# A change to a kernel

A Trainium2 kernel in raw Bass. Each change is traced through the code before it is run; then its result is given, and at the end why.

## The inputs

From the reference program:

~~~python
kernel_name = 'mk_conv_seq_d2_conv_nchw256_r2_6fe9de'
~~~

The reference program's inputs, by name, type and shape:

~~~text
x: float32 [8, 128, 32, 32]
L0_conv_norm_w: float32 [128]
L0_conv_norm_b: float32 [128]
L0_conv_wq: float32 [128, 128]
L0_conv_bq: float32 [128]
L0_conv_wk: float32 [128, 128]
L0_conv_bk: float32 [128]
L0_conv_wv: float32 [128, 128]
L0_conv_bv: float32 [128]
L0_conv_wp: float32 [128, 128]
L0_conv_bp: float32 [128]
L1_conv_w1: float32 [49, 32]
L1_conv_b1: float32 [32]
L1_conv_w2: float32 [32, 3]
L1_conv_b2: float32 [3]
L1_conv_wr: float32 [128, 128]
~~~

## The kernel

This version passes the check below. Parts that the changes do not touch are left out, as marked.

~~~python
from contextlib import ExitStack
import numpy as np
import concourse.bass as bass
from concourse import mybir
F32 = mybir.dt.float32
F32R = mybir.dt.float32r
ALU = mybir.AluOpType
ACT = mybir.ActivationFunctionType
AX = mybir.AxisListType
B, C, SIDE = 8, 128, 32
N = SIDE * SIDE
P = 128
HALF = 512
TILES = N // P
GROUPS = 16
GN_EPS = 1e-6
SCALE = float(C) ** -0.5
# ... lines 18 to 64 left out
def shape_tables():
# ... lines 66 to 74 left out
    for a in range(-r, r + 1):
# ... lines 76 to 79 left out
        o.append(z.T @ (dft.conj().T @ wrapped @ dft) @ z)
# ... lines 81 to 102 left out
    for c in range(2):
        for hl in range(16):
            for a in range(NZ):
                for q in range(NZ):
                    v = z[16 * c + hl, a]
                    syn[hl * NZ + q, T_PR + c * P + a * NZ + q] = v
                    for half in (0, LO):
                        syn[half + a * NZ + q, T_EX + c * CH + hl * NZ + q] = -v
    for third in (0, K_MID, K_LO):
        syn[third:third + NF, T_COS:T_COS + N] = \
# ... lines 113 to 126 left out
    for i, (a, b) in enumerate(taps):
# ... lines 128 to 137 left out
def attention_filter_kernel(nc, x, norm_w, norm_b, wq, bq, wk, bk, wv, bv, wp, bp, w1, b1, w2, b2,
                            wr, xt, ana, syn, gam, misc, out):
    x_v = x.rearrange("b c h w -> b c (h w)")
    out_v = out.rearrange("b c h w -> c b (h w)")
    with ExitStack() as ctx:
        def sb(name, shape, dt=F32):
            return ctx.enter_context(nc.sbuf_tensor(name, shape, dt))
        def sem(name):
            return ctx.enter_context(nc.semaphore(name))
        X = sb("X", [P, B * N])
        T = sb("T", [P, N])
        XTF = sb("XTF", [P, N])
        HNH, HNL = sb("HNH", [P, N], F32R), sb("HNL", [P, N], F32R)
        QH, QL = sb("QH", [P, N], F32R), sb("QL", [P, N], F32R)
        KH, KL = sb("KH", [P, N], F32R), sb("KL", [P, N], F32R)
        VH, VL = sb("VH", [P, TILES, P], F32R), sb("VL", [P, TILES, P], F32R)
        E = sb("E", [P, 4 * N])
        ETH = sb("ETH", [P, 2 * TILES * HALF], F32R)
        ETL = sb("ETL", [P, 2 * TILES * HALF], F32R)
        XTH, XTL = sb("XTH", [P, TILES, P], F32R), sb("XTL", [P, TILES, P], F32R)
        R = sb("R", [P, B * UR])
        ANH, ANL = sb("ANH", [P, UW], F32R), sb("ANL", [P, UW], F32R)
        MISC = sb("MISC", [P, M_END])
        WRAW = E[:, 0:5 * P].rearrange("p (i c) -> p i c", i=5)
        WT = E[:, 5 * P:9 * P].rearrange("p (i c) -> p i c", i=4)
        WPT = E[:, 9 * P:10 * P]
        WH, WL = sb("WH", [P, 4, P], F32R), sb("WL", [P, 4, P], F32R)
        VEC = sb("VEC", [P, 6])
# ... lines 166 to 171 stand in the diff
        GA, GB = sb("GA", [P, 1]), sb("GB", [P, 1])
        GAO = sb("GAO", [P, 1])
        MINUS_HALF, ONE = sb("MINUS_HALF", [P, 1]), sb("ONE", [P, 1])
        UNUSED = sb("UNUSED", [P, 1])
        NMX, RS, RI = sb("NMX", [P, 2]), sb("RS", [P, 4]), sb("RI", [P, 4])
        W1, B1, W2 = sb("W1", [NK, HID]), sb("B1", [HID, 1]), sb("W2", [HID, 3])
        B2 = sb("B2", [NK, 3])
        C25, W1S, HIDV = sb("C25", [NF, B]), sb("W1S", [NF, HID]), sb("HIDV", [HID, B])
        ML = sb("ML", [NK, ML_END, B])
        FR = R[:, :].rearrange("p (b u) -> p b u", b=B)[:, :, UO + 2 * CH:UO + UA]
        K = sb("K", [NK, B])
        K3 = sb("K3", [K_ROWS, 2 * B], F32R)
        PS = ctx.enter_context(nc.psum_tensor("PS", [P, 8 * HALF], F32))
        eye = MISC[:, M_EYE:M_EYE + P]
        avg = MISC[:, M_AVG:M_AVG + P]
        QI, KI, VI, RI_ = 0, 1, 2, 3
        def s_bank(t):
            return PS[:, (t % 2) * N:(t % 2 + 1) * N]
        def bank(i, n=HALF, parts=P):
            return PS[0:parts, i * HALF:i * HALF + n]
# ... lines 192 to 197 stand in the diff
        def carve(n):
            a = at[0]
            at[0] += n
            return ETH[:, a:a + n], ETL[:, a:a + n]
# ... lines 202 to 205 left out
        VTH, VTL = carve(4 * P)
        GH, GL = carve(4 * CH)
        ZH, ZL = carve(N)
        KB = carve(P)[0]
# ... lines 210 to 215 stand in the diff
        G3S = T[0:NK, 7 * P:8 * P]
        GC = T[0:CH, 5 * P:5 * P + B * 4 * NZ]
# ... lines 218 to 224 stand in the diff
            p_s v_mx a_exp v_ri g_scl p_tr a_hi v_lo
            p_pv v_x1 g_x1 p_xt a_xh v_xl p_u a_ur
            v_m2 a_mag p_c25 v_c25 p_hid v_hid p_par v_ml v_n2 a_nr a_lam v_ex a_ex p_sum v_k
            p_k3 a_k3 v_k3 g_g3z a_gam g_gam p_g v_g a_sh v_syl
# ... lines 229 to 232 left out
        def passes(hi1, lo1, hi2, lo2):
            return ((hi1, hi2), (hi1, lo2), (lo1, hi2))
# ... lines 235 to 249 left out
        def is_later(n):
            return not isinstance(n, int) or n > 0
        @block.sync
        def _(sp):
# ... lines 254 to 256 left out
            sp.wait_ge(s["d_vec"], 16 * 6)
# ... lines 258 to 264 left out
            for b in range(1, B):
                sp.dma_start(X[:, b * N:(b + 1) * N], x_v[b]).then_inc(s["d_xs"], 16)
# ... lines 267 to 277 left out
            with sp.Fori(0, B - 1) as b:
                sp.wait_ge(s["v_o"], 2 * b + 2)
                sp.dma_start(out_v[:, bass.ds(b, 1), :], X[:, bass.ds(b * N, N)])\
                    .then_inc(s["d_out"], 16)
            for h in range(2):
                half = slice(h * HALF, (h + 1) * HALF)
                sp.wait_ge(s["v_o"], 2 * (B - 1) + h + 1)
                sp.dma_start(out_v[:, B - 1, half], X[:, (B - 1) * N + h * HALF:][:, 0:HALF])\
# ... lines 286 to 288 left out
        def _(pe):
            def mm(o, a, b_, start, stop):
                return pe.matmul(o, a, b_, start=start, stop=stop)
            pe.wait_ge(s["d_misc"], 16)
            def group_norm_mean(n, bk_):
                pe.wait_ge(s["v_st"], 3 * n + 3)
                mm(bank(bk_)[:, GN1_AT:GN1_AT + 1], avg, MV[:, 0:1], True, True)\
                    .then_inc(s["p_gn1"], 1)
            def group_norm_variance(n, bk_):
                pe.wait_ge(s["v_gn"], 6 * n + 2)
                mm(bank(bk_)[:, GN2_AT:GN2_AT + 1], avg, GD[:], True, True).then_inc(s["p_gn2"], 1)
            group_norm_mean(0, PV_BANK)
            pe.wait_ge(s["d_w"], 16 * 3)
            pe.wait_ge(s["d_w2"], 16 * 2)
            for slot, i in enumerate((0, 1, 3, 4)):
                ins = pe.transpose(bank(MISC_BANK)[:, slot * P:(slot + 1) * P], WRAW[:, i, :], eye)
            ins.then_inc(s["p_wt"], 1)
            group_norm_variance(0, PV_BANK)
            pe.wait_ge(s["v_wpt"], 1)
            pe.wait_ge(s["v_gn"], 3)
            pe.wait_ge(s["d_vec"], 16 * 6)
            mm(bank(PV_BANK)[:, 0:P], WRAW[:, 2, :], WPT, True, True)
# ... lines 311 to 323 stand in the diff
                                                      HNH[:, h * HALF:(h + 1) * HALF],
# ... lines 325 to 337 stand in the diff
                                 r[:, h * HALF:(h + 1) * HALF], n == 0, n == 2)
                ins.then_inc(s["p_s"], 1)
            def transposes(b, t):
                pe.wait_ge(s["g_scl"], TILES * b + t + 1)
                for k in range(2):
                    if is_later(b) or t > 0:
                        pe.wait_ge(s["v_lo"], 2 * (TILES * b + t) + k - 1)
                    for j in range(4):
                        c0 = (t % 4) * N + (4 * k + j) * P
                        ins = pe.transpose(bank(ET_BANK + k)[:, j * P:(j + 1) * P],
                                           E[:, c0:c0 + P], eye)
                    ins.then_inc(s["p_tr"], 1)
            def values(b, h, c, pv=PV_BANK):
                if c == 0:
                    pe.wait_ge(s["v_lo"], 16 * b + 8 * h + 8)
                    if pv == PV_BANK and (is_later(b) or h > 0):
# ... lines 354 to 358 left out
                for j in (2 * c, 2 * c + 1):
                    e0 = (h * TILES + j) * HALF
                    for n, (a, r) in enumerate(passes(VH[:, j, :], VL[:, j, :],
                                                      ETH[:, e0:e0 + HALF], ETL[:, e0:e0 + HALF])):
                        ins = mm(bank(pv), a, r, j == 0 and n == 0, j == TILES - 1 and n == 2)
# ... lines 364 to 367 left out
            def out_project(p, h, nxt):
                pe.wait_ge(s["v_ol"], 2 * p + h + 1)
                if h == 0:
                    if is_later(p):
                        pe.wait_ge(s["a_ur"], p + 1)
                else:
                    pe.wait_ge(s["v_xl"], 2 * p + 1)
                    if nxt:
                        pe.wait_ge(s["v_gn"], 6 * p + 15)
                d_ = slice(h * HALF, (h + 1) * HALF)
                for n, (a, r) in enumerate(passes(WH[:, VI, :], WL[:, VI, :],
                                                  HNH[:, d_], HNL[:, d_])):
                    ins = mm(bank(MISC_BANK), a, r, n == 0, n == 2)
                ins.then_inc(s["p_op"], 1)
            def x1_transposes(p, h):
                pe.wait_ge(s["v_x1"], 2 * p + h + 1)
                for j in range(4):
                    c0 = h * HALF + j * P
                    ins = pe.transpose(bank(MISC_BANK)[:, j * P:(j + 1) * P], T[:, c0:c0 + P], eye)
                ins.then_inc(s["p_xt"], 1)
            def features(t, o):
                start, width, at = ana_cols(t)
                cols = slice(start, start + width)
                for n, (a, r) in enumerate(passes(XTH[:, t, :], XTL[:, t, :],
# ... lines 392 to 395 left out
            def analysis(p):
                pe.wait_ge(s["v_xl"], 2 * p + 2)
                pe.wait_ge(s["g_al"], 1)
# ... lines 399 to 401 left out
            def rt(n):
                pe.wait_ge(s["g_rst"], 2 * n + 2)
                if is_later(n):
# ... lines 405 to 407 left out
                for i, c in enumerate((1, 2, 3, 0)):
# ... lines 409 to 411 left out
            def r3(n, after_mix=True):
# ... lines 413 to 417 left out
                for c in range(2):
                    w = slice(T_PR + c * P, T_PR + (c + 1) * P)
                    d_ = slice((2 + c) * P, (3 + c) * P)
                    for a, r in passes(SYH[0:CH, w], SYL[0:CH, w], RTH[0:CH, d_], RTL[0:CH, d_]):
                        ins = mm(bank(5)[:, 0:P], a, r, m == 0, m == 5)
                        m += 1
                ins.then_inc(s["p_r3"], 1)
            def v3(n):
                pe.wait_ge(s["a_r3"], n + 1)
                pe.wait_ge(s["v_g3s"], n + 1)
                mm(bank(5)[:, P:2 * P], G3S, R3S, True, True).then_inc(s["p_v3"], 1)
            def vt(n):
                pe.wait_ge(s["v_gl"], n + 1)
                for i in range(4):
                    d_ = slice(i * P, (i + 1) * P)
                    g = slice(i * CH, (i + 1) * CH)
                    jobs = list(passes(GH[0:CH, g], GL[0:CH, g], RTH[0:CH, d_], RTL[0:CH, d_]))
                    if i >= 2:
                        if i == 2:
                            pe.wait_ge(s["v_v3l"], n + 1)
                        w = slice(T_EX + (i - 2) * CH, T_EX + (i - 1) * CH)
                        jobs += [(SYH[:, w], V3), (SYL[0:NK, w], V3[0:NK, :])]
                    for m, (a, r) in enumerate(jobs):
                        ins = mm(bank(6)[0:CH, d_], a, r, m == 0, m == len(jobs) - 1)
                ins.then_inc(s["p_vt"], 1)
            def khat(n, h):
# ... lines 444 to 446 left out
                if is_later(n):
                    pe.wait_ge(s["a_kh2"], 2 * n + h - 1)
                w = slice(T_COS + h * HALF, T_COS + (h + 1) * HALF)
                mm(bank(2 + h), KB[0:K_ROWS, :], SYH[0:K_ROWS, w], True, True)\
                    .then_inc(s["p_kh"], 1)
            def z(b, h):
                pe.wait_ge(s["v_vtl"], b + 1)
                jobs = []
                d_ = slice((2 + h) * P, (3 + h) * P)
                for a, r in passes(VTH[0:CH, d_], VTL[0:CH, d_], SYH[0:CH, T_U2:T_U2 + HALF],
                                   SYL[0:CH, T_U2:T_U2 + HALF]):
                    jobs.append((bank(h), a, r))
                w = slice(T_U1 + h * 256, T_U1 + (h + 1) * 256)
                grid = bank(h).rearrange("c (h w) -> c h w", w=SIDE)
                for i in range(2):
                    d_ = slice(i * P, (i + 1) * P)
                    for a, r in passes(VTH[0:CH, d_], VTL[0:CH, d_], SYH[0:CH, w], SYL[0:CH, w]):
                        jobs.append((grid[:, :, 16 * i:16 * (i + 1)], a,
                                     r.rearrange("c (h w) -> c h w", w=16)))
                for m, (o, a, r) in enumerate(jobs):
                    ins = mm(o, a, r, m == 0, m == len(jobs) - 1)
                ins.then_inc(s["p_z"], 1)
            def mix(b, h, last=False):
# ... lines 470 to 473 left out
                if is_later(b):
                    pe.wait_ge(s["v_o"], 2 * b + h - 1)
                d_ = slice(h * HALF, (h + 1) * HALF)
                for m, (a, r) in enumerate(passes(WH[:, RI_, :], WL[:, RI_, :],
                                                  ZH[:, d_], ZL[:, d_])):
                    ins = mm(bank(MIX_BANK[h]), a, r, m == 0, m == 2)
                ins.then_inc(s["p_o"], 1)
# ... lines 481 to 489 stand in the diff
                        values(p, 0, 2)
                    if cur:
                        if t >= 2:
                            pe.wait_ge(s["a_exp"], TILES * b + t - 1)
# ... lines 494 to 504 left out
                            values(p, 1, 1, pv=pv)
                            x1_transposes(p, 0)
                        if t == 4:
                            values(p, 1, 2, pv=pv)
# ... lines 509 to 514 stand in the diff
                    if t == 4:
                        if prev:
                            pe.wait_ge(s["v_xl"], 2 * p + 1)
                        if cur:
# ... lines 519 to 527 left out
                    if t == 6:
                        if prev:
                            out_project(p, 1, nxt)
                        if cur:
                            if not prev:
                                pe.wait_ge(s["v_w1s"], 1)
# ... lines 534 to 539 left out
                        if prev:
                            x1_transposes(p, 1)
                        if cur:
                            values(b, 0, 1)
# ... lines 544 to 549 stand in the diff
                        project(b + 1, KI, "p_k", N)
                    if prev:
                        analysis(p)
                else:
# ... lines 554 to 561 left out
            for b in range(B):
                ins = mm(A[0:NF, b:b + 1], R[:, b * UR + UO + 2 * CH + NF:b * UR + UO + UA],
# ... lines 564 to 566 left out
            mm(D[0:HID, 0:B], W1S[:], C25[:], True, True).then_inc(s["p_hid"], 1)
            pe.wait_ge(s["v_hid"], 1)
            for j in range(3):
                ins = mm(A[0:NK, 32 + j * B:32 + (j + 1) * B],
                         W2[:, j:j + 1].broadcast_to([HID, NK]), HIDV[:], True, True)
            ins.then_inc(s["p_par"], 1)
            def kernel_and_borders():
                pe.wait_ge(s["a_ex"], 1)
                mm(A[0:NK, 64:64 + B], MISC[0:NK, M_ONES:M_ONES + NK], ML[:, ML_K, :], True, True)\
                    .then_inc(s["p_sum"], 1)
                pe.wait_ge(s["v_k"], 1)
                for g, w in enumerate((M_SEL, M_SELT)):
                    ins = mm(A[0:K_ROWS, K3_AT + g * B:K3_AT + (g + 1) * B],
# ... lines 580 to 584 left out
                for i in range(2 * NZ):
                    ins = mm(bank(5)[0:CH, i * 2 * B:(i + 1) * 2 * B],
# ... lines 587 to 589 left out
                for i in range(NK):
                    ins = mm(bank(4)[0:NK, i * B:(i + 1) * B], GAM3R[:, i * NK:(i + 1) * NK],
# ... lines 592 to 601 left out
            def step(i, more):
                z(i, 0)
                if more:
                    r3(i + 1, after_mix=is_later(i))
# ... lines 606 to 611 left out
                mix(i, 0, last=more == 0)
                if more > 1:
                    rt(i + 2)
                mix(i, 1, last=more == 0)
# ... lines 616 to 622 stand in the diff
                act.dma_start(VEC[:, i:i + 1], v.rearrange("(c a) -> c a", a=1))\
                    .then_inc(s["d_vec"], 16)
# ... lines 625 to 634 stand in the diff
            def value_hi(b, k, prev):
                act.wait_ge(s["d_xt"], 16 * b + 16)
                if prev and k == 0:
                    act.wait_ge(s["p_vf"], b)
                if prev and k == 1:
                    act.wait_ge(s["p_pv"], 2 * b)
                act.activation(VH[:, 4 * k:4 * k + 4, :], xt_half(k), ACT.Copy)\
                    .then_inc(s["a_vh"], 1)
            def out_hi(p, h, pv=PV_BANK):
                act.wait_ge(s["p_pv"], 2 * p + h + 1)
# ... lines 645 to 653 stand in the diff
            def project_hi(dst, base, bias, done, out_sem, b):
                for h in range(2):
                    act.wait_ge(s[done], 2 * b + h + 1)
# ... lines 657 to 662 stand in the diff
                               bias=NMX[:, t % 2:t % 2 + 1],
                               accum_out=RS[:, t % 4:t % 4 + 1]).then_inc(s["a_exp"], 1)
            def et_hi(b, t):
                h, i = t // 4, t % 4
                et = ETH[:, :].rearrange("p (h j n) -> p h j n", h=2, j=TILES)
                for k in range(2):
                    act.wait_ge(s["p_tr"], 2 * (TILES * b + t) + k + 1)
                    act.activation(et[:, h, 4 * k:4 * k + 4, i * P:(i + 1) * P],
                                   bank(ET_BANK + k).rearrange("p (j n) -> p j n", j=4),
                                   ACT.Copy).then_inc(s["a_hi"], 1)
            def misc_hi(dst, done, n, out_sem):
                act.wait_ge(s[done], n)
                act.activation(dst, bank(MISC_BANK).rearrange("p (j n) -> p j n", j=4), ACT.Copy)\
                    .then_inc(s[out_sem], 1)
            def k_hi(n):
                if is_later(n):
# ... lines 679 to 681 left out
                act.activation(KB[0:K_ROWS, :], K3[:, bass.ds(n, 1)].bitcast(F32)
                               .broadcast_to([K_ROWS, P]), ACT.Copy).then_inc(s["a_kbh"], 1)
            def g_hi(n):
                act.wait_ge(s["v_gf"], n + 1)
                if is_later(n):
                    act.wait_ge(s["p_vt"], n)
                act.activation(GH[0:CH, :], GF[0:CH, :], ACT.Copy).then_inc(s["a_gh"], 1)
            def khat_copy(n, h):
                act.wait_ge(s["p_kh"], 2 * n + h + 1)
                if is_later(n):
                    act.wait_ge(s["g_kx"], 2 * n + h - 1)
                act.activation(KHAT[:, h * HALF:(h + 1) * HALF], bank(2 + h), ACT.Copy)\
                    .then_inc(s["a_kh2"], 1)
            def copy(dst, src, done, n, out_sem):
                act.wait_ge(s[done], n)
                act.activation(dst, src, ACT.Copy).then_inc(s[out_sem], 1)
            def z_hi(b, h):
                d_ = slice(h * HALF, (h + 1) * HALF)
                copy(ZH[:, d_], ZF[:, d_], "v_z", 2 * b + h + 1, "a_zh")
# ... lines 701 to 707 left out
                copy(VTH[0:CH, :], bank(6, HALF, CH), "p_vt", n + 1, "a_vth")
            def image(b, cur, prev, nxt):
                p = b - 1
                if not cur:
# ... lines 712 to 720 stand in the diff
                        misc_hi(XTH[:, 0:4, :], "p_xt", 2 * p + 1, "a_xh")
                    if cur and t >= 2:
                        et_hi(b, t - 2)
                    if prev and t == 1:
# ... lines 725 to 728 left out
                    if t == 2 and not cur:
                        act.wait_ge(s["d_syn"], 32)
                        act.wait_ge(s["p_pv"], 2 * p + 1)
                        act.activation(SYH[:, 0:T_COS], SYF, ACT.Copy).then_inc(s["a_sh"], 1)
                        act.activation(SYH[:, T_COS:T_END], COSF[:], ACT.Copy)\
# ... lines 734 to 748 left out
                if nxt:
                    project_hi(QH, 0, BQS[:, 0:1], "p_q", "a_qh", b + 1)
                    project_hi(KH, N, VEC[:, 3:4], "p_k", "a_kh", b + 1)
                if prev:
                    act.wait_ge(s["p_u"], p + 1)
                    act.activation(R[:, bass.ds(p * UR, UR)],
                                   bank(MISC_BANK if cur else LAST_U_BANK, UR), ACT.Copy)\
# ... lines 756 to 764 left out
            act.activation(GAMR, GAMS, ACT.Copy).then_inc(s["a_gam"], 1)
            def roots():
# ... lines 767 to 769 left out
                act.activation(GAM3R, GAM3S, ACT.Copy).then_inc(s["a_gam"], 1)
            def first():
                roots()
                act.wait_ge(s["v_ex"], 1)
                act.activation(ML[:, ML_K, :], ML[:, ML_E, :], ACT.Exp, scale=-1.0)\
                    .then_inc(s["a_ex"], 1)
                act.wait_ge(s["p_k3"], 1)
                act.activation(K3[:], bank(6)[0:K_ROWS, K3_AT:K3_AT + 2 * B], ACT.Copy)\
# ... lines 778 to 805 left out
        def _(dve):
            TT, TS, STT = dve.tensor_tensor, dve.tensor_scalar, dve.scalar_tensor_tensor
            def stats(n):
                for h in range(2):
                    dve.bn_stats(STAT[:, 6 * h:6 * h + 6], X[:, bass.ds(n * N + h * HALF, HALF)])\
                        .then_inc(s["v_st"], 1)
                dve.wait_ge(s["v_st"], 3 * n + 2)
            def stats_end():
                dve.bn_aggr(MV[:], STAT[:]).then_inc(s["v_st"], 1)
            def group_norm_a(n, bk_):
                dve.wait_ge(s["p_gn1"], n + 1)
                TT(GM[:], bank(bk_)[:, GN1_AT:GN1_AT + 1], MV[:, 0:1], ALU.subtract)\
                    .then_inc(s["v_gn"], 1)
                dve.wait_ge(s["v_gn"], 6 * n + 1)
                TS(GD[:], GM[:], GM[:, 0:1], MV[:, 1:2], ALU.mult, ALU.add)\
                    .then_inc(s["v_gn"], 1)
            def group_norm_b(n, bk_):
                dve.wait_ge(s["p_gn2"], n + 1)
                TS(GS[:], bank(bk_)[:, GN2_AT:GN2_AT + 1], GN_EPS, None, ALU.add)\
                    .then_inc(s["v_gn"], 1)
            def group_norm_c(n):
                if is_later(n):
                    dve.wait_ge(s["v_gao"], n)
                    dve.wait_ge(s["p_bv"], n)
                dve.wait_ge(s["g_gn"], n + 1)
                TS(GA[:], GD[:], VEC[:, 0:1], None, ALU.mult).then_inc(s["v_gn"], 1)
                dve.wait_ge(s["v_gn"], 6 * n + 4)
                TS(GS[:], GM[:], MV[:, 0:1], GA[:, 0:1], ALU.add, ALU.mult)\
                    .then_inc(s["v_gn"], 1)
                dve.wait_ge(s["v_gn"], 6 * n + 5)
                TS(GB[:], GS[:], -1.0, VEC[:, 1:2], ALU.mult, ALU.add).then_inc(s["v_gn"], 1)
                dve.wait_ge(s["v_gn"], 6 * n + 6)
            def bias_of(n):
# ... lines 839 to 877 stand in the diff
                    dve.wait_ge(s[done], 2 * b + h + 1)
# ... lines 879 to 884 stand in the diff
                    .then_inc(s["v_mx"], 1)
            def row_sum(b, t):
                dve.wait_ge(s["a_exp"], TILES * b + t + 1)
                dve.reciprocal(RI[:, t % 4:t % 4 + 1], RS[:, t % 4:t % 4 + 1])\
                    .then_inc(s["v_ri"], 1)
            def et_lo(b, t):
                h, i = t // 4, t % 4
                etl, eth = (e[:, :].rearrange("p (h j n) -> p h j n", h=2, j=TILES)
                            for e in (ETL, ETH))
                for k in range(2):
                    dve.wait_ge(s["a_hi"], 2 * (TILES * b + t) + k + 1)
                    part = (slice(None), h, slice(4 * k, 4 * k + 4), slice(i * P, (i + 1) * P))
                    TT(etl[part], bank(ET_BANK + k).rearrange("p (j n) -> p j n", j=4),
                       eth[part].bitcast(F32), ALU.subtract).then_inc(s["v_lo"], 1)
            def misc_lo(lo, hi, done, n, out_sem):
                dve.wait_ge(s[done], n)
                TT(lo, bank(MISC_BANK).rearrange("p (j n) -> p j n", j=4), hi.bitcast(F32),
                   ALU.subtract).then_inc(s[out_sem], 1)
            def out_lo(p, h, pv=PV_BANK):
                d_ = slice(h * HALF, (h + 1) * HALF)
                dve.wait_ge(s["a_oh"], 2 * p + h + 1)
                STT(out=HNL[:, d_], in0=bank(pv), scalar=GAO[:, 0:1],
                    in1=HNH[:, d_].bitcast(F32), op0=ALU.mult, op1=ALU.subtract)\
                    .then_inc(s["v_ol"], 1)
            def residual(p, h):
# ... lines 910 to 912 left out
                STT(out=T[:, h * HALF:(h + 1) * HALF], in0=bank(MISC_BANK),
                    scalar=BV[:, bass.ds(p, 1)], in1=X[:, bass.ds(p * N + h * HALF, HALF)],
                    op0=ALU.add, op1=ALU.add).then_inc(s["v_x1"], 1)
            def lo(dst, full, hi, done, n, out_sem):
                dve.wait_ge(s[done], n)
                TT(dst, full, hi.bitcast(F32), ALU.subtract).then_inc(s[out_sem], 1)
            def g_full(n):
                if is_later(n):
                    dve.wait_ge(s["v_gl"], n)
                gc = GC[:, bass.ds(n * 4 * NZ, 4 * NZ)]
                TT(GF[0:CH, :].rearrange("p (c w q) -> p c w q", c=4, w=16),
                   gc.rearrange("p (c a q) -> p c a q", c=4, a=1).broadcast_to([CH, 4, 16, NZ]),
                   MISC[0:CH, M_MASK:M_MASK + 16].rearrange("p (c w q) -> p c w q", c=1, q=1)
                   .broadcast_to([CH, 4, 16, NZ]), ALU.mult).then_inc(s["v_gf"], 1)
            def g3_copy(n):
                if is_later(n):
# ... lines 929 to 941 left out
            def z_sum(b, h):
                d_ = slice(h * HALF, (h + 1) * HALF)
                dve.wait_ge(s["p_z"], 2 * b + h + 1)
                dve.wait_ge(s["g_kx"], 2 * b + h + 1)
                if is_later(b):
                    dve.wait_ge(s["g_zl"], 2 * b + h - 1)
                TT(ZF[:, d_], bank(h), KX[:, d_], ALU.add).then_inc(s["v_z"], 1)
            def z_lo_last(h):
                d_ = slice(h * HALF, (h + 1) * HALF)
                lo(ZL[:, d_], ZF[:, d_], ZH[:, d_], "a_zh", 2 * (B - 1) + h + 1, "v_zl")
            def result(b, h):
                dve.wait_ge(s["p_o"], 2 * b + h + 1)
                xs = X[:, bass.ds(b * N + h * HALF, HALF)]
                TT(xs, bank(MIX_BANK[h]), xs, ALU.add).then_inc(s["v_o"], 1)
# ... lines 956 to 963 stand in the diff
                        residual(p, 0)
                    if prev and t == 4:
                        misc_lo(XTL[:, 0:4, :], XTH[:, 0:4, :], "a_xh", 2 * p + 1, "v_xl")
                    if cur and t == 6:
                        if prev:
                            dve.wait_ge(s["v_ol"], 2 * b)
                        dve.tensor_copy(GAO[:], GA[:]).then_inc(s["v_gao"], 1)
                    if cur:
                        row_max(b, t)
                    if nxt and t == 6:
                        group_norm_c(b + 1)
# ... lines 975 to 978 left out
                    if nxt and t == 2:
                        dve.wait_ge(s["d_xs"], 16 * (B - 1))
                        stats(b + 1)
                    if nxt and t == 5:
                        group_norm_b(b + 1, MISC_BANK)
# ... lines 984 to 996 left out
                        if not cur:
                            rt_lo(0)
                        out_lo(p, 1, pv)
                    if nxt and t == 6:
# ... lines 1001 to 1006 stand in the diff
                            .then_inc(s["v_w1s"], 1)
                    if t == 2 and not cur:
                        dve.wait_ge(s["a_sh"], 2)
                        TT(SYL[:, 0:T_COS], SYF, SYH[:, 0:T_COS].bitcast(F32), ALU.subtract)\
                            .then_inc(s["v_syl"], 1)
                        mid = SYH[K_MID:K_LO, T_COS:T_END]
                        TT(mid, COSF[K_MID:K_LO, :], mid.bitcast(F32),
                           ALU.subtract).then_inc(s["v_syl"], 1)
# ... lines 1015 to 1018 left out
                if nxt:
                    project_lo(QL, QH, 0, BQS[:, 0:1], "a_qh", "v_ql", b + 1)
                    project_lo(KL, KH, N, VEC[:, 3:4], "a_kh", "v_kl", b + 1)
# ... lines 1022 to 1024 left out
            TT(FR, FR, FR, ALU.mult).then_inc(s["v_m2"], 1)
            dve.wait_ge(s["v_m2"], 1)
            TT(FR[:, :, 0:NF], FR[:, :, 0:NF], FR[:, :, NF:2 * NF], ALU.add)\
# ... lines 1028 to 1031 left out
            TS(HIDV[:], D[0:HID, 0:B], B1[:, 0:1], 0.0, ALU.add, ALU.max).then_inc(s["v_hid"], 1)
# ... lines 1033 to 1042 left out
            def params():
                dve.wait_ge(s["p_par"], 1)
                for j, row in enumerate((ML_P, ML_P + 1, ML_P2)):
                    small(TS(ML[:, row, :], A[0:NK, 32 + j * B:32 + (j + 1) * B], B2[:, j:j + 1],
                             None, ALU.add))
                settle()
            def mlp_kernel():
                small(STT(out=m(ML_ABS, 2), in0=m(ML_P, 2), scalar=-1.0, in1=m(ML_P, 2),
                          op0=ALU.mult, op1=ALU.max))
# ... lines 1052 to 1054 left out
                small(TS(m(ML_TINY), m(ML_BIG), 1e-36, None, ALU.is_lt))
                small(TS(m(ML_RB), m(ML_BIG), 1e-36, None, ALU.max))
# ... lines 1057 to 1059 left out
                small(TT(m(ML_S, 4), m(ML_P, 4), wide(ML_RB, 4), ALU.mult))
                settle()
                p1 = ML[:, ML_S + 1:ML_S + 4:2, :]
                small(TT(p1, p1, wide(ML_TINY, 2), ALU.add))
                settle()
                small(TT(m(ML_SQ, 2), m(ML_S, 2), m(ML_S, 2), ALU.mult))
                settle()
                TT(m(ML_N2), m(ML_SQ), m(ML_SQ + 1), ALU.add).then_inc(s["v_n2"], 1)
                small(TS(m(ML_GE), m(ML_S + 1), 0.0, None, ALU.is_lt))
                small(TS(m(ML_GE + 1), m(ML_S + 1), 0.0, None, ALU.is_ge))
                small(TS(m(ML_SGN), m(ML_S), 0.0, None, ALU.is_ge))
                settle()
                small(TS(m(ML_SGN), m(ML_SGN), 2.0, -1.0, ALU.mult, ALU.add))
                dve.wait_ge(s["a_nr"], 1)
                small(TT(m(ML_M), m(ML_A + 1), m(ML_NR), ALU.add))
                settle()
                small(TT(m(ML_D), m(ML_M), m(ML_A), ALU.subtract))
                small(TT(m(ML_NN), m(ML_M), m(ML_M), ALU.mult))
                settle()
                small(TT(m(ML_SC, 2), m(ML_GE, 2), wide(ML_D, 2), ALU.mult))
                small(TT(m(ML_NN), m(ML_NN), m(ML_SQ), ALU.add))
                settle()
                small(TT(m(ML_SC, 2), m(ML_SC, 2), wide(ML_A, 2), ALU.add))
                small(dve.reciprocal(m(ML_RN), m(ML_NN)))
                settle()
                small(TT(m(ML_SC), m(ML_SC), m(ML_SGN), ALU.mult))
                settle()
                x_, y_ = MISC[0:NK, M_XY:M_XY + 1], MISC[0:NK, M_XY + 1:M_XY + 2]
                small(TS(m(ML_UV, 2), m(ML_SC, 2), x_, None, ALU.mult))
                dve.wait_ge(s["a_lam"], 1)
                small(TS(m(ML_L2), m(ML_LAM), KEPS, None, ALU.add))
                settle()
                small(STT(out=m(ML_UV), in0=m(ML_SC + 1), scalar=y_, in1=m(ML_UV), op0=ALU.mult,
                          op1=ALU.subtract))
                small(STT(out=m(ML_UV + 1), in0=m(ML_SC), scalar=y_, in1=m(ML_UV + 1),
                          op0=ALU.mult, op1=ALU.add))
                small(dve.reciprocal(m(ML_L2), m(ML_L2)))
                settle()
                small(STT(out=m(ML_LAM, 2), in0=m(ML_LAM, 2), scalar=2.0, in1=m(ML_LAM, 2),
                          op0=ALU.mult, op1=ALU.mult))
                small(TT(m(ML_UV, 2), m(ML_UV, 2), m(ML_UV, 2), ALU.mult))
                settle()
                small(dve.reciprocal(m(ML_LAM, 2), m(ML_LAM, 2)))
                small(TT(m(ML_UV, 2), m(ML_UV, 2), wide(ML_RN, 2), ALU.mult))
                settle()
                small(TT(m(ML_UV, 2), m(ML_UV, 2), m(ML_LAM, 2), ALU.mult))
                settle()
                TT(m(ML_E), m(ML_UV), m(ML_UV + 1), ALU.add).then_inc(s["v_ex"], 1)
                dve.wait_ge(s["p_sum"], 1)
                small(TS(ML[:, ML_RS, :], A[0:NK, 64:64 + B], KEPS, None, ALU.add))
# ... lines 1110 to 1112 left out
                TT(K[:], ML[:, ML_K, :], ML[:, ML_RS, :], ALU.mult).then_inc(s["v_k"], 1)
# ... lines 1114 to 1166 left out
        def _(pool):
            TT = pool.tensor_tensor
            pool.memset(MINUS_HALF[:], -0.5).then_inc(s["g_one"], 1)
            pool.memset(ONE[:], 1.0).then_inc(s["g_one"], 1)
            pool.memset(UNUSED[:], 0.0).then_inc(s["g_zero"], 1)
            pool.memset(GAO[:], 1.0).then_inc(s["g_x1"], 1)
            pool.wait_ge(s["g_one"], 1)
            def rstd(n):
                pool.wait_ge(s["v_gn"], 6 * n + 3)
                TT(GD[:], GS[:], MINUS_HALF[:], ALU.pow).then_inc(s["g_gn"], 1)
            def hn_lo(b):
                pool.wait_ge(s["a_hh"], b + 2)
                for h in range(2):
                    d_ = slice(h * HALF, (h + 1) * HALF)
                    TT(HNL[:, d_], XTF[:, d_], HNH[:, d_].bitcast(F32), ALU.subtract)\
                        .then_inc(s["g_hl"], 1)
            def value_lo(b, k):
# ... lines 1184 to 1190 stand in the diff
                pool.wait_ge(s["v_ri"], TILES * b + t + 1)
                e = E[:, (t % 4) * N:(t % 4 + 1) * N]
                TT(e, e, RI[:, t % 4:t % 4 + 1].broadcast_to([P, N]), ALU.mult)\
                    .then_inc(s["g_scl"], 1)
            def keep_x1(p, h):
                pool.wait_ge(s["v_x1"], 2 * p + h + 1)
                pool.tensor_copy(X[:, bass.ds(p * N + h * HALF, HALF)],
                                 T[:, h * HALF:(h + 1) * HALF]).then_inc(s["g_x1"], 1)
            def rst(n):
                if is_later(n):
# ... lines 1201 to 1208 left out
            def k_x1(n, h):
                d_ = slice(h * HALF, (h + 1) * HALF)
                pool.wait_ge(s["a_kh2"], 2 * n + h + 1)
                if is_later(n):
                    pool.wait_ge(s["v_z"], 2 * n + h - 1)
                TT(KX[:, d_], KHAT[:, d_], X[:, bass.ds(n * N + h * HALF, HALF)], ALU.mult)\
                    .then_inc(s["g_kx"], 1)
            def z_lo(b, h):
                d_ = slice(h * HALF, (h + 1) * HALF)
                pool.wait_ge(s["a_zh"], 2 * b + h + 1)
                TT(ZL[:, d_], ZF[:, d_], ZH[:, d_].bitcast(F32), ALU.subtract)\
                    .then_inc(s["g_zl"], 1)
            def image(b, cur, prev, nxt):
                p = b - 1
                for t in range(TILES):
# ... lines 1224 to 1231 left out
                    if nxt and t == 5:
                        rstd(b + 1)
                    if cur:
                        scale(b, t)
# ... lines 1236 to 1243 left out
            for n, (full, part) in enumerate(((GAMS, GAMR), (GAM3S, GAM3R))):
# ... lines 1245 to 1250 left out
                TT(mid, full[K_MID:K_LO, :], mid.bitcast(F32), ALU.subtract)\
# ... lines 1252 to 1287 left out
~~~

## The check

Each version is built for the chip and then run in the instruction-level simulator with its race detector on. The run must end, and the outputs must be finite and agree with the reference within bounds. A version can fail by a data race, a semaphore race, a deadlock, NaN or inf, wrong values, a read of memory that it has not written, or a refusal by the build. The simulator fills memory that was never written with NaN and refuses most reads of bytes that still belong to an earlier tile.

## Change 1, to the kernel above

~~~diff
--- before.py
+++ after.py
@@ -166,6 +166,7 @@
         WVF = sb("WVF", [P, P])
         BQS, BVP = sb("BQS", [P, 1]), sb("BVP", [P, 1])
         BV = sb("BV", [P, B])
+        BQK0 = sb("BQK0", [P, 2])
         STAT = sb("STAT", [P, 12])
         MV = sb("MV", [P, 2])
         GM, GD, GS = sb("GM", [P, 1]), sb("GD", [P, 1]), sb("GS", [P, 1])
@@ -192,6 +193,7 @@
         ET_BANK, PV_BANK, MISC_BANK = 4, 6, 7
         K3_AT = 96
         GN1_AT, GN2_AT, GN3_AT, W1S_AT = 256, 288, 304, 320
+        BQK_AT = 384
         LAST_PV_BANK, LAST_U_BANK = 0, 1
         MIX_BANK = (5, 7)
         at = [0]
@@ -210,6 +212,7 @@
         GAM3R, GAMR = carve(NK * NK)
         GAM3R, GAMR = GAM3R[0:K_ROWS, :], GAMR[0:K_ROWS, 0:GAM]
         GAMS, GAM3S = E[0:K_ROWS, 0:GAM], E[0:K_ROWS, GAM:GAM + NK * NK]
+        W0H, W0L = (e[:, 0:2 * P].rearrange("p (i c) -> p i c", i=2) for e in (ETH, ETL))
         KHAT, KX, ZF, GF = E[:, 0:N], E[:, N:2 * N], E[:, 2 * N:3 * N], E[:, 3 * N:3 * N + 4 * CH]
         RST = T[:, 0:4 * P]
         R3S = T[0:NK, 4 * P:5 * P]
@@ -218,7 +221,7 @@
         G3C = E[0:NK, 3 * N + 4 * CH:3 * N + 4 * CH + B * NK]
         names = """
             d_x0 d_xs d_xt d_w d_w2 d_vec d_misc d_ana d_syn d_mlp d_gam d_out
-            g_one g_zero p_wt v_wpt v_wt p_bvp v_bvp v_bqs a_wh v_wl a_ah g_al p_w1s v_w1s a_root
+            d_x0b g_x0l v_wvf p_gb v_bq0 v_wl0 a_wh0 g_one g_zero p_wt v_wpt v_wt p_bvp v_bvp v_bqs a_wh v_wl a_ah g_al p_w1s v_w1s a_root
             v_st p_gn1 p_gn2 v_gn g_gn v_t a_hh v_hl g_hl
             p_q a_qh v_ql p_k a_kh v_kl p_vf a_vh g_vl
             a_oh v_ol p_op p_bv v_bv v_gao
@@ -311,13 +314,13 @@
             mm(bank(PV_BANK)[:, P:P + 1], WPT, VEC[:, 4:5], True, True).then_inc(s["p_bvp"], 1)
             def group_norm_bias(n):
                 pe.wait_ge(s["v_gn"], 6 * n + 6)
+                if not is_later(n):
+                    pe.wait_ge(s["v_wvf"], 1)
                 mm(bank(MISC_BANK)[:, GN3_AT:GN3_AT + 1], WVF[:], GB[:], True, True)\
                     .then_inc(s["p_bv"], 1)
             def project(of, w, done, base):
                 for h in range(2):
-                    if base == 0 and not is_later(of):
-                        pe.wait_ge(s["v_hl"], h + 1)
-                    elif base == 0:
+                    if base == 0:
                         pe.wait_ge(s["g_hl"], 2 * of + h - 1)
                     o = PS[:, base + h * HALF:base + (h + 1) * HALF]
                     for n, (a, r) in enumerate(passes(WH[:, w, :], WL[:, w, :],
@@ -325,13 +328,36 @@
                                                       HNL[:, h * HALF:(h + 1) * HALF])):
                         ins = mm(o, a, r, n == 0, n == 2)
                     ins.then_inc(s[done], 1)
+            def project_first(w, done, base, h):
+                bk_ = base + h * HALF
+                d_ = slice(h * HALF, (h + 1) * HALF)
+                pe.wait_ge(s["a_wh0"], 1)
+                pe.wait_ge(s["a_hh"], h + 1)
+                for n, (a, r) in enumerate(passes(W0H[:, w, :], W0L[:, w, :],
+                                                  HNH[:, d_], HNL[:, d_])):
+                    if n == 1:
+                        pe.wait_ge(s["g_x0l"], h + 1)
+                    if n == 2:
+                        pe.wait_ge(s["v_wl0"], 1)
+                    ins = mm(PS[:, bk_:bk_ + HALF], a, r, n == 0, n == 2)
+                ins.then_inc(s[done], 1)
+            def bias_first():
+                pe.wait_ge(s["v_gn"], 6)
+                for w in (QI, KI):
+                    ins = mm(bank(PV_BANK)[:, BQK_AT + w:BQK_AT + w + 1], WT[:, w, :], GB[:],
+                             True, True)
+                ins.then_inc(s["p_gb"], 1)
             def scores(b, t):
                 q0 = slice(t * P, (t + 1) * P)
                 for n, (a, r) in enumerate(passes(QH[:, q0], QL[:, q0], KH, KL)):
-                    if t == 0 and n == 0:
+                    if t == 0 and n == 0 and not is_later(b):
+                        pe.wait_ge(s["v_kl"], 2)
+                    elif t == 0 and n == 0:
                         pe.wait_ge(s["v_ql"], 2 * b + 2)
                         pe.wait_ge(s["a_kh"], 2 * b + 2)
-                    if t == 0 and n == 1:
+                    if t == 1 and n == 0 and not is_later(b):
+                        pe.wait_ge(s["v_ql"], 2)
+                    if t == 0 and n == 1 and is_later(b):
                         pe.wait_ge(s["v_kl"], 2 * b + 2)
                     for h in range(2):
                         ins = mm(s_bank(t)[:, h * HALF:(h + 1) * HALF], a,
@@ -481,9 +507,11 @@
             def image(b, cur, prev, nxt):
                 p = b - 1
                 if not prev:
-                    pe.wait_ge(s["v_wl"], 1)
-                    project(0, QI, "p_q", 0)
-                    project(0, KI, "p_k", N)
+                    project_first(QI, "p_q", N, 0)
+                    bias_first()
+                    project_first(KI, "p_k", 0, 0)
+                    project_first(KI, "p_k", 0, 1)
+                    project_first(QI, "p_q", N, 1)
                 pv = PV_BANK if cur else LAST_PV_BANK
                 for t in range(TILES):
                     if prev and t == 0:
@@ -509,6 +537,7 @@
                     else:
                         if t == 3:
                             pe.wait_ge(s["d_mlp"], 16 * 4)
+                            pe.wait_ge(s["v_bvp"], 1)
                             mm(bank(PV_BANK)[0:NF, W1S_AT:W1S_AT + HID],
                                MISC[0:NK, M_SEL:M_SEL + NF], W1[:], True, True)\
                                 .then_inc(s["p_w1s"], 1)
@@ -544,6 +573,8 @@
                 if cur:
                     transposes(b, 6)
                     if nxt:
+                        if not prev:
+                            pe.wait_ge(s["v_wl"], 1)
                         pe.wait_ge(s["a_exp"], TILES * b + TILES - 1)
                         project(b + 1, QI, "p_q", 0)
                         pe.wait_ge(s["a_exp"], TILES * b + TILES)
@@ -616,7 +647,8 @@
             synthesis(first, step, pe)
         @block.scalar
         def _(act):
-            act.dma_start(X[:, 0:N], x_v[0]).then_inc(s["d_x0"], 16)
+            for done, half in (("d_x0", slice(0, HALF)), ("d_x0b", slice(HALF, N))):
+                act.dma_start(X[:, half], x_v[0][:, half]).then_inc(s[done], 16)
             for i, w in ((3, wp), (2, wv)):
                 act.dma_start(WRAW[:, i, :], w).then_inc(s["d_w2"], 16)
             for i, v in enumerate((norm_w, norm_b, bq, bk, bv, bp)):
@@ -625,10 +657,8 @@
             act.wait_ge(s["g_one"], 2)
             act.wait_ge(s["g_zero"], 1)
             act.activation(UNUSED[:], ONE[:], ACT.Exp).then_inc(s["a_root"], 1)
-            act.wait_ge(s["v_wt"], 4)
-            act.activation(WH[:], WT, ACT.Copy).then_inc(s["a_wh"], 1)
             def hn_hi(b, prev):
-                act.wait_ge(s["v_t"], b + 2)
+                act.wait_ge(s["v_t"], b + 1)
                 if prev:
                     act.wait_ge(s["p_op"], 2 * b - 2)
                 act.activation(HNH[:], XTF[:], ACT.Copy).then_inc(s["a_hh"], 1)
@@ -645,9 +675,15 @@
                 act.activation(HNH[:, h * HALF:(h + 1) * HALF], bank(pv), ACT.Identity,
                                scale=GAO[:, 0:1]).then_inc(s["a_oh"], 1)
             for h in range(2):
-                act.wait_ge(s["v_t"], h + 1)
-                act.activation(HNH[:, h * HALF:(h + 1) * HALF], T[:, h * HALF:(h + 1) * HALF],
+                act.wait_ge(s["d_x0b" if h else "d_x0"], 16)
+                act.activation(HNH[:, h * HALF:(h + 1) * HALF], X[:, h * HALF:(h + 1) * HALF],
                                ACT.Copy).then_inc(s["a_hh"], 1)
+            act.wait_ge(s["v_wt"], 2)
+            act.wait_ge(s["v_gn"], 4)
+            act.activation(W0H, WT[:, 0:2, :], ACT.Identity, scale=GA[:, 0:1])\
+                .then_inc(s["a_wh0"], 1)
+            act.wait_ge(s["v_wt"], 4)
+            act.activation(WH[:], WT, ACT.Copy).then_inc(s["a_wh"], 1)
             act.wait_ge(s["d_ana"], 16)
             act.activation(ANH[:, 0:UA], R[:, 0:UA], ACT.Copy).then_inc(s["a_ur"], 1)
             act.activation(ANH[:, UA:UW], R[:, UA:UW], ACT.Copy).then_inc(s["a_ah"], 1)
@@ -657,6 +693,11 @@
                     act.activation(dst[:, h * HALF:(h + 1) * HALF],
                                    PS[:, base + h * HALF:base + (h + 1) * HALF], ACT.Identity,
                                    bias=bias).then_inc(s[out_sem], 1)
+            def project_hi_first(dst, base, i, done, out_sem, h):
+                act.wait_ge(s[done], h + 1)
+                act.activation(dst[:, h * HALF:(h + 1) * HALF],
+                               PS[:, base + h * HALF:base + (h + 1) * HALF], ACT.Identity,
+                               bias=BQK0[:, i:i + 1]).then_inc(s[out_sem], 1)
             def exp(b, t):
                 act.wait_ge(s["v_mx"], TILES * b + t + 1)
                 act.activation(E[:, (t % 4) * N:(t % 4 + 1) * N], s_bank(t), ACT.Exp,
@@ -712,9 +753,11 @@
                     act.wait_ge(s["a_root"], 1)
                     act.activation(UNUSED[:], ONE[:], ACT.Sqrt).then_inc(s["a_root"], 1)
                 if not prev:
-                    act.wait_ge(s["v_bqs"], 1)
-                    project_hi(QH, 0, BQS[:, 0:1], "p_q", "a_qh", b)
-                    project_hi(KH, N, VEC[:, 3:4], "p_k", "a_kh", b)
+                    act.wait_ge(s["v_bq0"], 2)
+                    project_hi_first(QH, N, 0, "p_q", "a_qh", 0)
+                    project_hi_first(KH, 0, 1, "p_k", "a_kh", 0)
+                    project_hi_first(KH, 0, 1, "p_k", "a_kh", 1)
+                    project_hi_first(QH, N, 0, "p_q", "a_qh", 1)
                 pv = PV_BANK if cur else LAST_PV_BANK
                 for t in range(TILES):
                     if prev and t == 4:
@@ -839,39 +882,45 @@
                 dve.wait_ge(s["p_bv"], n + 1)
                 TT(BV[:, n:n + 1] if isinstance(n, int) else BV[:, bass.ds(n, 1)],
                    bank(MISC_BANK)[:, GN3_AT:GN3_AT + 1], BVP[:], ALU.add).then_inc(s["v_bv"], 1)
-            dve.wait_ge(s["d_x0"], 16)
-            stats(0)
+            for h in range(2):
+                dve.wait_ge(s["d_x0b" if h else "d_x0"], 16)
+                dve.bn_stats(STAT[:, 6 * h:6 * h + 6], X[:, h * HALF:(h + 1) * HALF])\
+                    .then_inc(s["v_st"], 1)
+            dve.wait_ge(s["v_st"], 2)
             stats_end()
             group_norm_a(0, PV_BANK)
             dve.wait_ge(s["p_wt"], 1)
             mb = bank(MISC_BANK)
             dve.tensor_copy(WPT, mb[:, 2 * P:3 * P]).then_inc(s["v_wpt"], 1)
+            group_norm_b(0, PV_BANK)
             TS(WT[:, QI, :], mb[:, 0:P], SCALE, None, ALU.mult).then_inc(s["v_wt"], 1)
             dve.tensor_copy(WT[:, KI, :], mb[:, P:2 * P]).then_inc(s["v_wt"], 1)
+            group_norm_c(0)
+            dve.wait_ge(s["a_wh0"], 1)
+            for i in range(2):
+                STT(out=W0L[:, i, :], in0=WT[:, i, :], scalar=GA[:, 0:1],
+                    in1=W0H[:, i, :].bitcast(F32), op0=ALU.mult, op1=ALU.subtract)\
+                    .then_inc(s["v_wl0"], 1)
             dve.tensor_copy(WT[:, RI_, :], mb[:, 3 * P:4 * P]).then_inc(s["v_wt"], 1)
-            group_norm_b(0, PV_BANK)
-            dve.wait_ge(s["p_bvp"], 1)
-            dve.tensor_copy(WT[:, VI, :], bank(PV_BANK)[:, 0:P]).then_inc(s["v_wt"], 1)
-            dve.tensor_copy(WVF[:], bank(PV_BANK)[:, 0:P])
             dve.wait_ge(s["d_vec"], 16 * 6)
-            TT(BVP[:], bank(PV_BANK)[:, P:P + 1], VEC[:, 5:6], ALU.add).then_inc(s["v_bvp"], 1)
             TS(BQS[:], VEC[:, 2:3], SCALE, None, ALU.mult).then_inc(s["v_bqs"], 1)
-            group_norm_c(0)
+            dve.wait_ge(s["v_bqs"], 1)
+            dve.wait_ge(s["p_gb"], 1)
+            for i, b_ in enumerate((BQS[:], VEC[:, 3:4])):
+                TT(BQK0[:, i:i + 1], bank(PV_BANK)[:, BQK_AT + i:BQK_AT + i + 1], b_, ALU.add)\
+                    .then_inc(s["v_bq0"], 1)
+            def weights_end():
+                dve.tensor_copy(WT[:, VI, :], bank(PV_BANK)[:, 0:P]).then_inc(s["v_wt"], 1)
+                dve.tensor_copy(WVF[:], bank(PV_BANK)[:, 0:P]).then_inc(s["v_wvf"], 1)
+                TT(BVP[:], bank(PV_BANK)[:, P:P + 1], VEC[:, 5:6], ALU.add)\
+                    .then_inc(s["v_bvp"], 1)
+                dve.wait_ge(s["a_wh"], 1)
+                TT(WL[:], WT, WH[:].bitcast(F32), ALU.subtract).then_inc(s["v_wl"], 1)
+                dve.wait_ge(s["v_bvp"], 1)
             def hn(b):
                 dve.wait_ge(s["g_vl"], 2 * b)
                 TS(XTF[:], X[:, bass.ds(b * N, N)], GA[:], GB[:],
                    ALU.mult, ALU.add).then_inc(s["v_t"], 1)
-            for h in range(2):
-                d_ = slice(h * HALF, (h + 1) * HALF)
-                TS(T[:, d_], X[:, d_], GA[:], GB[:], ALU.mult, ALU.add).then_inc(s["v_t"], 1)
-            dve.wait_ge(s["a_wh"], 1)
-            TT(WL[:], WT, WH[:].bitcast(F32), ALU.subtract).then_inc(s["v_wl"], 1)
-            for h in range(2):
-                d_ = slice(h * HALF, (h + 1) * HALF)
-                dve.wait_ge(s["a_hh"], h + 1)
-                TT(HNL[:, d_], T[:, d_], HNH[:, d_].bitcast(F32), ALU.subtract)\
-                    .then_inc(s["v_hl"], 1)
-            dve.wait_ge(s["v_bvp"], 1)
             def project_lo(dst, hi, base, bias, done, out_sem, b):
                 for h in range(2):
                     d_ = slice(h * HALF, (h + 1) * HALF)
@@ -879,6 +928,12 @@
                     STT(out=dst[:, d_], in0=PS[:, base + h * HALF:base + (h + 1) * HALF],
                         scalar=bias, in1=hi[:, d_].bitcast(F32), op0=ALU.add, op1=ALU.subtract)\
                         .then_inc(s[out_sem], 1)
+            def project_lo_first(dst, hi, base, i, done, out_sem, h):
+                d_ = slice(h * HALF, (h + 1) * HALF)
+                dve.wait_ge(s[done], h + 1)
+                STT(out=dst[:, d_], in0=PS[:, base + h * HALF:base + (h + 1) * HALF],
+                    scalar=BQK0[:, i:i + 1], in1=hi[:, d_].bitcast(F32), op0=ALU.add,
+                    op1=ALU.subtract).then_inc(s[out_sem], 1)
             def row_max(b, t):
                 dve.wait_ge(s["p_s"], TILES * b + t + 1)
                 dve.tensor_reduce(NMX[:, t % 2:t % 2 + 1], s_bank(t), AX.X, ALU.max, negate=True)\
@@ -956,8 +1011,11 @@
             def image(b, cur, prev, nxt):
                 p = b - 1
                 if not prev:
-                    project_lo(QL, QH, 0, BQS[:, 0:1], "a_qh", "v_ql", b)
-                    project_lo(KL, KH, N, VEC[:, 3:4], "a_kh", "v_kl", b)
+                    dve.wait_ge(s["v_bq0"], 2)
+                    project_lo_first(QL, QH, N, 0, "a_qh", "v_ql", 0)
+                    project_lo_first(KL, KH, 0, 1, "a_kh", "v_kl", 0)
+                    project_lo_first(KL, KH, 0, 1, "a_kh", "v_kl", 1)
+                    project_lo_first(QL, QH, N, 0, "a_qh", "v_ql", 1)
                 pv = PV_BANK if cur else LAST_PV_BANK
                 for t in range(TILES):
                     if prev and t == 3:
@@ -1001,6 +1059,8 @@
                         hn(b + 1)
                     if prev and t == 6:
                         residual(p, 1)
+                    if not prev and t == 1:
+                        weights_end()
                     if not prev and t == 3:
                         dve.wait_ge(s["p_w1s"], 1)
                         dve.tensor_copy(W1S[:], bank(PV_BANK)[0:NF, W1S_AT:W1S_AT + HID])\
@@ -1184,7 +1244,13 @@
                 pool.wait_ge(s["a_vh"], 2 * b + k + 1)
                 TT(VL[:, 4 * k:4 * k + 4, :], xt_half(k),
                    VH[:, 4 * k:4 * k + 4, :].bitcast(F32), ALU.subtract).then_inc(s["g_vl"], 1)
-            rstd(0)
+            for h in range(2):
+                d_ = slice(h * HALF, (h + 1) * HALF)
+                pool.wait_ge(s["a_hh"], h + 1)
+                TT(HNL[:, d_], X[:, d_], HNH[:, d_].bitcast(F32), ALU.subtract)\
+                    .then_inc(s["g_x0l"], 1)
+                if h == 0:
+                    rstd(0)
             pool.wait_ge(s["a_ah"], 1)
             TT(ANL[:], R[:, 0:UW], ANH[:].bitcast(F32), ALU.subtract).then_inc(s["g_al"], 1)
             def scale(b, t):
~~~

### Trace

1. Hunks in order.
- New SBUF `BQK0` [P,2]; `BQK_AT = 384`, a column in the PV bank (bank 6).
- `W0H`, `W0L` alias columns 0:256 of `ETH`/`ETL`.
- New semaphores `d_x0b g_x0l v_wvf p_gb v_bq0 v_wl0 a_wh0`.
- PE: `group_norm_bias` waits `v_wvf`; `project` loses its `v_hl` arm; `project_first` and `bias_first` are added; the first-image waits in `scores` change; `image` issues four first projections, and at t==3 waits `v_bvp`; before the next projection it waits `v_wl`.
- ACT: x0 is loaded in halves; the `v_wt` 4 wait and the `WH` copy move down; `hn_hi` waits `b + 1`; `HNH` comes from X; `W0H` is added; `project_hi_first` is added.
- DVE: prelude reordered, `W0L`, `BQK0`, `weights_end`, `project_lo_first`; `weights_end()` is called at t==1.
- Pool: `HNL` from X, with `rstd(0)` between the halves.

2. Does the split load keep the counts right? `d_x0` and `d_x0b` each receive 16, and ACT and DVE each wait 16 on the half they read. The first `bn_stats` pair gives `v_st` 2 and `bn_aggr` gives 3, which PE awaits in `group_norm_mean(0, ...)` as 3*0+3. Closed.

3. Group norm chain for n=0. `group_norm_a` brings `v_gn` to 1, 2; PE uses 2 for `p_gn2`; `group_norm_b(0, PV_BANK)` gives 3. Pool does the h=0 subtract after `a_hh` 1 (needing only `d_x0`), then `rstd(0)` on `v_gn` 3, giving `g_gn` 1. `group_norm_c(0)` makes GA (4), GS (5), GB (6), and ends on a wait for 6. ACT needs `v_gn` 4 and `v_wt` 2 for `W0H`. DVE issues QI and KI before `group_norm_c`, so both come. No cycle here.

4. Does PE reach `bias_first`? Before it, PE needs `v_wpt` 1, `v_gn` 3, `d_vec`, then in `project_first(QI, "p_q", N, 0)` it needs `a_wh0` 1, `a_hh` 1, `g_x0l` 1 and `v_wl0` 1. All come from steps above and the two `W0L` STTs. Then `v_gn` 6, and `p_gb` becomes 1. DVE then passes `p_gb` and writes `BQK0`, so `v_bq0` reaches 2.

5. Is each half of `W0L` awaited? The DVE loop increments `v_wl0` once for QI (1) and once for KI (2). `project_first` waits only `pe.wait_ge(s["v_wl0"], 1)` for either w. Its third pass with w=KI reads `W0L[:, 1, :]`, written by the second STT. Between them PE waits `v_gn` 6, which precedes both STTs. Nothing printed orders the KI STT before that read: a possible data race. In time, the two small STTs come after one `a_wh0`, while PE runs QI's third matmul, two bias matmuls and two KI matmuls first, so the bytes are probably there. An ordering-based detector could still object.

6. Operands. The Trainium skill's ScalarE page allows scale as a [128,1] pointer, which fits `scale=GA[:, 0:1]`. `W0L` uses two SBUF tensors starting at partition 0. Pool reads only SBUF in `TT(HNL[:, d_], X[:, d_], ...)`. `BQK_AT` 384,385 lie beyond the 0:129 values and the 256..351 columns in bank 6. Legal.

7. Who overwrites the aliases? `et_hi(0, 0)` writes `ETH` only after `p_tr` 1; that PE transpose is issued after all first projections, and the TensorE page says MATMULs complete in program order. The reads of `W0H` and `W0L` on PE are closed by `act.wait_ge(s["p_tr"], ...)`, and by `a_hi` on DVE.

8. Who supplies `v_wt` 4? Increments on DVE: QI → 1, KI → 2, RI_ → 3 in the prelude. The fourth, `dve.tensor_copy(WT[:, VI, :], bank(PV_BANK)[:, 0:P])`, now sits inside `def weights_end()`. Its only call is `if not prev and t == 1: weights_end()` in the DVE `image`. The name is new, so unchanged left-out lines cannot call it.

9. When does ACT need 4? ACT's straight-line code is: HNH halves, `v_wt` 2, `v_gn` 4, `W0H`, then `act.wait_ge(s["v_wt"], 4)`, then the `WH` copy, then the ANH copies, and only afterwards `image(0, ...)`, whose `project_hi_first` gives `a_qh` 1.

10. Can DVE reach t==1 without ACT passing that wait? DVE `image` for the first image begins with `dve.wait_ge(s["v_bq0"], 2)`, satisfied by step 4, then `project_lo_first(QL, QH, N, 0, "a_qh", "v_ql", 0)`, which waits `a_qh` 1. `a_qh` is still 0: ACT sits at `v_wt` 4 while the semaphore is 3. DVE sits before the t loop, so `weights_end` is never issued. The wait cycle is ACT `v_wt` ≥ 4 → DVE `weights_end` → DVE `a_qh` ≥ 1 → ACT `project_hi_first`. It depends on no timing.

11. Could another engine break it? PE finishes the four first projections once `a_hh` 2 and `g_x0l` 2 arrive, then `scores` waits `v_kl` 2, which DVE never gives. Pool waits for `a_ah` 1 after its HNL work, but ACT issues that after the blocked wait. Neither increments `v_wt` or `a_qh`. All compute engines stop.

12. Remaining places. `hn_hi` at `b + 1`: the prelude no longer raises `v_t`, so `hn(1)` gives 1; the scalar call for that image was previously b+2 with two prelude increments, hence its argument is b = 0 for image 1, consistent. `weights_end` waits `a_wh` 1 after its own fourth increment, consistent in itself, but it is never reached.

13. Weighing. The circular wait in step 10 is certain on every schedule, in the first image. The under-counted `v_wl0` is met a little earlier, but may well not be caught, since the writer likely finishes in time. The forecast is a hang, with the race as second candidate.

Verdict before the run: it deadlocks (chance of passing: 2 in 100).

### Result

The version failed with a data race.

~~~text
RaceCondition: Single-core race (core 0)
READ(VEC) without proper synchronization with prior op WRITE(VEC) that updates d_vec to 16, but this READ only waited on d_vec >= 0. The prior op is SDMA packets on HWDGE queue of Activation (qActDynamicHW) engines 0,1,2,3,4,5,6,7,8,9,10,11,12,13,14,15 (#4 on engine 0).
Prior Instruction I-1538 : ACT DMACopy out=[dt.float32@VEC_set:[[6, 128], [1, 1]]] in=[dt.float32@in_L0_conv_norm_w_set:[[1, 128], [1, 1]]] queue=qActDynamicHW mode=Copy oob_is_err=True cce_op=AluOpType.bypass single_packet=False ant_dge_precooked=True  update:S[d_vec]+=16
Current Instruction I-2072 : DVE TensorScalarPtr wait:S[g_gn]>=1 out=[dt.float32@GA_set:[[1, 128], [1, 1]]] in=[dt.float32@GD_set:[[1, 128], [1, 1]], dt.float32@VEC_set:[[6, 128], [1, 1]]] op0=AluOpType.mult reverse0=False op1=AluOpType.bypass reverse1=False apply_transpose=False is_tensor_scalar_addr=False is_scalar_tensor_tensor=False is_tensor_tensor_scan=False negate_second_output=False  update:S[v_gn]++1
~~~

## Trying a fix

I-2072 is the `GA` multiply in `group_norm_c(0)`. It reads `VEC` with d_vec >= 0, while I-1538 writes `norm_w` and adds 16. The change moved that call above `dve.wait_ge(s["d_vec"], 16 * 6)`. Six loads need the full 96, so the wait must precede the call.

Same slips elsewhere: `W0L` KI needs `v_wl0` 2. ACT waits `v_wt` 4 before `a_qh`, whereas `weights_end` follows it. `WT` spans `E` columns 640 to 1151, part of which `exp(0, 0)` overwrites, so the `WH` and `WL` work must be complete before `exp(0, 0)`; placing both before the first `row_max` serves. Lastly `hn(1)` now raises `v_t` to 1, and hidden calls likely pass the next image, as `p_op` at `2 * b - 2` suggests, so `hn_hi` needs `b`.

~~~diff
--- before.py
+++ after.py
@@ -339,5 +339,5 @@
                         pe.wait_ge(s["g_x0l"], h + 1)
                     if n == 2:
-                        pe.wait_ge(s["v_wl0"], 1)
+                        pe.wait_ge(s["v_wl0"], w + 1)
                     ins = mm(PS[:, bk_:bk_ + HALF], a, r, n == 0, n == 2)
                 ins.then_inc(s[done], 1)
@@ -659,5 +659,5 @@
             act.activation(UNUSED[:], ONE[:], ACT.Exp).then_inc(s["a_root"], 1)
             def hn_hi(b, prev):
-                act.wait_ge(s["v_t"], b + 1)
+                act.wait_ge(s["v_t"], b)
                 if prev:
                     act.wait_ge(s["p_op"], 2 * b - 2)
@@ -683,6 +683,4 @@
             act.activation(W0H, WT[:, 0:2, :], ACT.Identity, scale=GA[:, 0:1])\
                 .then_inc(s["a_wh0"], 1)
-            act.wait_ge(s["v_wt"], 4)
-            act.activation(WH[:], WT, ACT.Copy).then_inc(s["a_wh"], 1)
             act.wait_ge(s["d_ana"], 16)
             act.activation(ANH[:, 0:UA], R[:, 0:UA], ACT.Copy).then_inc(s["a_ur"], 1)
@@ -759,4 +757,6 @@
                     project_hi_first(KH, 0, 1, "p_k", "a_kh", 1)
                     project_hi_first(QH, N, 0, "p_q", "a_qh", 1)
+                    act.wait_ge(s["v_wt"], 4)
+                    act.activation(WH[:], WT, ACT.Copy).then_inc(s["a_wh"], 1)
                 pv = PV_BANK if cur else LAST_PV_BANK
                 for t in range(TILES):
@@ -896,4 +896,5 @@
             TS(WT[:, QI, :], mb[:, 0:P], SCALE, None, ALU.mult).then_inc(s["v_wt"], 1)
             dve.tensor_copy(WT[:, KI, :], mb[:, P:2 * P]).then_inc(s["v_wt"], 1)
+            dve.wait_ge(s["d_vec"], 16 * 6)
             group_norm_c(0)
             dve.wait_ge(s["a_wh0"], 1)
@@ -903,5 +904,4 @@
                     .then_inc(s["v_wl0"], 1)
             dve.tensor_copy(WT[:, RI_, :], mb[:, 3 * P:4 * P]).then_inc(s["v_wt"], 1)
-            dve.wait_ge(s["d_vec"], 16 * 6)
             TS(BQS[:], VEC[:, 2:3], SCALE, None, ALU.mult).then_inc(s["v_bqs"], 1)
             dve.wait_ge(s["v_bqs"], 1)
@@ -918,4 +918,5 @@
                 TT(WL[:], WT, WH[:].bitcast(F32), ALU.subtract).then_inc(s["v_wl"], 1)
                 dve.wait_ge(s["v_bvp"], 1)
+                dve.wait_ge(s["v_wl"], 1)
             def hn(b):
                 dve.wait_ge(s["g_vl"], 2 * b)
@@ -1017,4 +1018,5 @@
                     project_lo_first(KL, KH, 0, 1, "a_kh", "v_kl", 1)
                     project_lo_first(QL, QH, N, 0, "a_qh", "v_ql", 1)
+                    weights_end()
                 pv = PV_BANK if cur else LAST_PV_BANK
                 for t in range(TILES):
@@ -1060,6 +1062,4 @@
                     if prev and t == 6:
                         residual(p, 1)
-                    if not prev and t == 1:
-                        weights_end()
                     if not prev and t == 3:
                         dve.wait_ge(s["p_w1s"], 1)
~~~

The full `d_vec` count now precedes every DVE read of `VEC`. ACT reaches `v_wt` 4 only after the four `project_hi_first` calls, and DVE supplies it after the matching low parts, so the cycle is gone. `row_max(0, 0)` follows `v_wl`, which keeps `exp(0, 0)` off `WT`. The main risk is a left-out wait on a count that the change altered, such as `v_t` or `v_hl`, or another race that the first one hid. Chance of passing: 70 in 100.

The patched version passed the check.

The pass confirms the patched version under the check; it was not run on a chip. The `d_vec` wait cures the reported race. `weights_end` now precedes the first `row_max`, so `row_max(0, 0)` and `exp(0, 0)` come after the `WL` work; the printed waits of `scores(0, 0)` do not include it. `exp(0, 0)` overwrites `WT` only up to column 1023; `exp(0, 1)` takes the rest. The `hn_hi` threshold rests on a guess at left-out calls, and no run tested the other hunks alone.

## Why change 1 failed

The rule is that only the full count of a DMA semaphore shows that the data has landed, as the Trainium skill's DMA page states. Before the change, a DVE wait for all six loads stood ahead of `group_norm_c(0)`. No other engine supplies that order: PE issues the matmul behind `p_gn2`, and so the start of the `g_gn` chain, before its own `d_vec` wait. A chip could read stale VEC and compute a wrong GA.

The trace in hindsight. Step 3 went wrong. It counted only `v_gn` and `g_gn` for `group_norm_c(0)` and took the operands as ready, though the diff prints the `d_vec` wait below the moved call. Step 4 listed `d_vec` for PE only.

Step 12 is also wrong on `hn_hi`. With two prelude `v_t` increments and a wait for `b + 2`, `hn(1)` giving 3 means that b is 1, not 0. Without them `b + 1` would ask for 2 where `hn(1)` gives 1: a further likely hang, not run.

Step 7 looked at `ETH` and `ETL` only. `WT` lies in `E`, and the call at t == 1 left its last uses behind `exp(0, 0)`. The cycle of step 10 holds by the printed code, but the run stopped at the race first. The patched version breaks the cycle by moving ACT's `v_wt` wait and the `WH` copy behind the four `project_hi_first` calls. It orders the uses of `WT` before `exp(0, 0)` by moving `weights_end` ahead of the first `row_max`.

The missing order of step 5 holds too, and `w + 1` supplies it. Step 13's remark that finishing in time may hide such a race is unsupported, as the message judges by waits.

To carry over. When a call is moved above a wait in a prelude, list every operand the callee reads and find the wait on the same engine, or a chain through others, that covers each DMA-filled one. When work is deferred, check which later writes reuse the buffers it reads. When prelude increments are removed, recompute the later thresholds from the first real call.
